# A change to a kernel

A Trainium2 kernel in Tile for eight cores. Each change is traced through the code before it is run; then its result is given, and at the end why.

## The inputs

From the reference program:

~~~python
kernel_name = 'mk_conv_preact_d4_conv_nchw16_r2_52a106'
~~~

The reference program's inputs, by name, type and shape, before any split over the cores:

~~~text
x: bfloat16 [8, 16, 64, 64]
L0_conv_W: bfloat16 [4, 4, 48, 48, 3, 3]
L0_conv_b: bfloat16 [4, 4, 48]
L1_conv_weight: bfloat16 [16, 16, 3, 3]
L2_conv_base_weight: bfloat16 [16, 16, 9, 9]
L2_conv_spline_weight: bfloat16 [16, 16, 9, 9, 8]
L2_conv_spline_scaler: bfloat16 [16, 16, 9, 9]
L2_conv_bias_weight: bfloat16 [16]
L3_conv_combinator: bfloat16 [16, 144]
L3_conv_bias: bfloat16 [16]
~~~

## The kernel

This version passes the check below.

~~~python
import ml_dtypes
import numpy as np
import concourse.bass as bass
import concourse.tile as tile
from concourse import mybir
from concourse.kernels.custom_comms.mesh import tile_mesh_allgather_device
AF = mybir.ActivationFunctionType
ALU = mybir.AluOpType
F32 = mybir.dt.float32
BF = mybir.dt.bfloat16
F16 = mybir.dt.float16
PSUM = bass.MemoryType.PSUM
RIGHT, UP, DOWN = 0, 1, 2
GROUPS = {
    (0, 0): (DOWN, RIGHT), (0, 1): (DOWN, UP, RIGHT), (0, 2): (DOWN, UP, RIGHT), (0, 3): (UP, RIGHT),
    (1, 0): (DOWN, RIGHT), (1, 1): (DOWN, UP, RIGHT), (1, 2): (DOWN, UP, RIGHT), (1, 3): (UP, RIGHT),
    (2, 0): (DOWN, RIGHT), (2, 1): (DOWN, UP, RIGHT), (2, 2): (DOWN, UP, RIGHT), (2, 3): (UP, RIGHT),
    (3, 0): (DOWN,), (3, 1): (DOWN,), (3, 2): (DOWN,), (3, 3): (RIGHT,),
}
BASE = 12
RAWW = 168
NP = 27
SW = 68
def krows(c, r):
    return 64 if c == 0 else 128
def packed(c, r):
    return c == 0 or r == 3
def parity_q(c, r):
    return (c + r + 1) % 2 == 1
def nmask(deltas, force0=()):
    m = np.zeros((128, 4), np.float32)
    for q, d in enumerate(deltas):
        for n in (-1, 0, 1, 2):
            for ys in range(2):
                ok = d is not None and 0 <= n + d + ys <= 2 and (q, n) not in force0
                m[q * 32 + ys * 16:q * 32 + ys * 16 + 16, 2 - n] = float(ok)
    return m
def input_shard_spec():
    return {"x": (("core_a", "core_b", "hbm"), None, None, None)}
def kernel(tc, ins, outs):
    nc = tc.nc
    out = outs[0]
    bfn = ml_dtypes.bfloat16
    def const(arr, name, dt=np.float32):
        return nc.inline_tensor(np.ascontiguousarray(arr.astype(dt)), name=name)
    pi = np.arange(128)
    fconst = np.zeros((128, 280), np.float32)
    fconst[:, 0:128] = (pi[:, None] // 16 == pi[None, :] % 16 // 2) / 8192.0
    fconst[:, 128:256] = (pi[:, None] % 16 // 2 == pi[None, :] % 16 // 2) / 8192.0
    for p in range(128):
        for G in range(2):
            s = 4 * G + p // 32
            fconst[p, 256 + G] = 5.5 - (s + 2)
            v = abs(5.5 - (s + 2))
            fconst[p, 276 + G] = -max(2 - v, 0.0) ** 3
            fconst[p, 278 + G] = -max(1 - v, 0.0) ** 3
    fconst[:, 259] = fconst[:, 277] - 4 * fconst[:, 279]
    fconst[:, 260:264] = nmask([0, 2, 0, 2])
    fconst[:, 264:268] = nmask([0, 0, 2, 2])
    fconst[:, 268:272] = nmask([0, -1, 0, 1], {(3, 0), (3, -1), (3, 2)})
    fconst[:, 272:276] = nmask([0, 0, 0, 0])
    bc = np.zeros((128, 576), np.float32)
    bc[:, 0:128] = np.eye(128)
    for q in range(4):
        for p in range(32):
            bc[q * 32 + p, 128 + np.arange(4) * 32 + p] = 1.0
    for p in range(128):
        bc[p, 448 + p // 16 % 2 * 64 + p % 16 * 4 + p // 32] = 1.0
    bc[0, 256:272] = 1.0
    bc[1, 272:288] = 1.0
    bc[0, 288:352] = -1e30
    bc[1, 352:416] = -1e30
    with (
        tc.tile_pool(name="s", bufs=1) as sp,
        tc.tile_pool(name="w", bufs=2) as wp,
        tc.tile_pool(name="stg", bufs=4) as stg,
        tc.manual_schedule(),
    ):
        cb = sp.tile([128, 576], BF, name="cb")
        cf = sp.tile([128, 280], F32, name="cf")
        xs = sp.tile([128, 512], BF, name="xs")
        xE = sp.tile([128, 8, 64], BF, name="xE")
        xQ = sp.tile([64, 32, 64], BF, name="xQ")
        bsrc = sp.tile([50, 16], BF, name="bsrc")
        raw = sp.tile([128, NP, RAWW], BF, name="raw")
        raw1 = sp.tile([128, RAWW], BF, name="raw1")
        raw3 = sp.tile([128, 48 * 6], BF, name="raw3")
        swt = sp.tile([128, 2, 9, 9, 8], BF, name="swt")
        sct = sp.tile([128, 2, 9, 9], BF, name="sct")
        bwt = sp.tile([128, 2, 9, 9], BF, name="bwt")
        raw2 = sp.tile([128, 3, RAWW], BF, name="raw2")
        warm = sp.tile([128, 1], F32, name="warm")
        expo = sp.tile([128, 1], F32, name="expo")
        x_in = ins["x"]
        xr = x_in[0].rearrange("c (t y) w -> y c t w", y=2)
        Wrow = ins["L0_conv_W"].rearrange("c r (h o) i a b -> (c r h o) (i a b)", h=1)
        def rep8(ap):
            return bass.AP(ap.tensor, ap.offset, [[0, 8]] + [list(a) for a in ap.ap])
        def wload(q, j, delta, p0, p1, eng=nc.sync):
            d0 = BASE - 3 * delta
            eng.dma_start(out=raw[32 * q:32 * q + 32, p0:p1, d0:d0 + 144],
                              in_=Wrow[32 * p0:32 * p1, j * 144:j * 144 + 144].rearrange("(p k) f -> k p f", k=32))
        nc.vector.memset(expo[:], -0.5)
        wz = sp.tile([128, 512], BF, name="wz")
        nc.vector.memset(wz[:], 0.0)
        nc.vector.memset(raw[0:64, 0:6, 0:16], 0.0)
        nc.vector.memset(raw[0:64, 0:6, 150:RAWW], 0.0)
        nc.vector.memset(xQ[:, 0:32:31], 0.0)
        cfd = const(fconst, "cff")
        def cload(eng, p0, p1):
            eng.dma_start(out=cf[:, p0:p1], in_=cfd[:, p0:p1])
        def cbload(eng, p0, p1):
            eng.dma_start(out=cb[:, p0:p1], in_=cbd[:, p0:p1])
        cbd = const(bc, "cbf", bfn)
        nc.sync.dma_start(out=xs[:], in_=x_in[0].rearrange("c (a y) w -> (c a) (y w)", a=8))
        cload(nc.sync, 0, 128)
        nc.scalar.activation(warm[:], expo[:], AF.Silu)
        wload(0, 0, 0, 0, 6)
        wload(1, 0, 2, 0, 6)
        nc.scalar.dma_start(out=xQ[16:32, 0:32], in_=xr[0])
        nc.scalar.dma_start(out=xQ[32:48, 0:32], in_=xr[1])
        cload(nc.sync, 256, 280)
        nc.sync.dma_start(out=xQ[0:16, 1:32], in_=xr[1, :, 0:31])
        nc.sync.dma_start(out=xQ[48:64, 0:31], in_=xr[0, :, 1:32])
        cbload(nc.gpsimd, 0, 128)
        nc.gpsimd.dma_start(out=bsrc[0:48], in_=ins["L0_conv_b"].rearrange("c r (g o) -> (c r g) o", g=3))
        cbload(nc.sync, 128, 576)
        nc.gpsimd.memset(raw[:, 6:NP, 0:16], 0.0)
        nc.gpsimd.memset(raw[:, 6:NP, 150:RAWW], 0.0)
        nc.gpsimd.memset(raw3[:], 0.0)
        nc.gpsimd.memset(raw1[:], 0.0)
        nc.gpsimd.memset(raw2[:], 0.0)
        for c in range(1, 4):
            p0, p1 = 6 * c, 6 * c + 6
            wload(0, 0, 0, p0, p1)
            wload(1, 1, -1, p0, p1)
            wload(2, 2, 0, p0, p1)
            wload(3, 1, 1, p0, p1)
            if c == 1:
                nc.sync.dma_start(out=swt[:].rearrange("p a b c d -> p (a b c d)"),
                                  in_=ins["L2_conv_spline_weight"].rearrange("o (i j) k n s -> (o i) (j k n s)", j=2))
                nc.sync.dma_start(out=sct[:].rearrange("p a b c -> p (a b c)"),
                                  in_=ins["L2_conv_spline_scaler"].rearrange("o (i j) k n -> (o i) (j k n)", j=2))
            if c == 2:
                for q, j, delta in ((0, 0, 0), (1, 1, 0), (2, 0, 2), (3, 1, 2)):
                    d0 = BASE - 3 * delta
                    nc.sync.dma_start(
                        out=raw[32 * q:32 * q + 32, 24:27, d0:d0 + 144],
                        in_=ins["L0_conv_W"][1:4, 3, 0:32].rearrange("c o i a b -> o c (i a b)")[:, :, j * 144:j * 144 + 144])
        nc.sync.dma_start(out=bwt[:].rearrange("p a b c -> p (a b c)"),
                          in_=ins["L2_conv_base_weight"].rearrange("o (i j) k n -> (o i) (j k n)", j=2))
        nc.sync.dma_start(out=bsrc[48:49], in_=ins["L2_conv_bias_weight"].rearrange("(a o) -> a o", a=1))
        nc.sync.dma_start(out=bsrc[49:50], in_=ins["L3_conv_bias"].rearrange("(a o) -> a o", a=1))
        nc.sync.dma_start(out=raw1[:, BASE:BASE + 144], in_=rep8(ins["L1_conv_weight"].rearrange("o i a b -> o (i a b)")))
        nc.sync.dma_start(out=raw3[:, 96:240], in_=rep8(ins["L3_conv_combinator"][:, :]))
        cload(nc.sync, 128, 256)
        xv = x_in[0].rearrange("c (h t y) w -> h y c t w", h=4, y=2)
        for h in range(4):
            for y in range(2):
                nc.sync.dma_start(out=xE[h * 32 + y * 16:h * 32 + y * 16 + 16], in_=xv[h, y])
        ident = cb[:, 0:128]
        repl = cb[:, 128:256]
        edgeE = cb[:, 256:288]
        edgeTop = cb[:, 288:352]
        edgeBot = cb[:, 352:416]
        gmat = cf[:, 128:256]
        perm = cb[:, 448:576]
        slab = {}
        def make_slab(c, r):
            s = sp.tile([128, 34, SW], BF, name=f"slab{c}{r}", tag=f"slab{0 if c == 3 and r < 2 else c}{r}")
            slab[c, r] = s
            k = krows(c, r)
            nc.vector.memset(s[0:k, :, 1:67:65], 0.0)
            nc.vector.memset(s[0:k, 0:2, 2:66], 0.0)
            nc.vector.memset(s[0:k, 32:34, 2:66], 0.0)
            if r == 0 and c > 0:
                nc.gpsimd.memset(s[64:96].rearrange("p a b -> p (a b)").bitcast(mybir.dt.uint32), 0)
        T = sp.tile([128, 3, 2, 2 * NP, 32], BF, name="T")
        def zbuild(k, p0, p1, moff, ns=(-1, 0, 1, 2), act=True):
            z = wp.tile([128, 4, 3, 6, 32], BF, name="z", bufs=2)
            def turn(n):
                a = raw[0:k, p0, BASE + 3 * n:BASE + 3 * n + 1]
                nc.vector.transpose(z[0:k, 2 - n, :, 0:p1 - p0].rearrange("p k a b -> p a k b"),
                                    bass.AP(a.tensor, a.offset, [a.ap[0], [RAWW, p1 - p0], [1, 3], [3, 2], [9, 16]]))
            def move(n):
                rd, yo = (0, 0 - n) if n < 1 else (1, 2 - n)
                dst = T[0:k, :, rd, 2 * p0:2 * p1, 16 * yo:16 * yo + 16]
                src = z[0:k, 2 - n, :, 0:p1 - p0].rearrange("p k a (b c) -> p k (a b) c", b=2)
                mask = cf[0:k, moff + 2 - n:moff + 3 - n]
                if act and n % 2:
                    nc.gpsimd.tensor_scalar(dst, src, mask, None, op0=ALU.mult)
                elif act is True:
                    nc.scalar.activation(dst, src, AF.Copy, scale=mask)
                else:
                    nc.vector.tensor_scalar(dst, src, mask, None, op0=ALU.mult)
            return [(lambda n=n: turn(n), lambda n=n: move(n)) for n in ns]
        def wblock(c, r, g, rd, kx):
            k = krows(c, r)
            it = 2 * (23 + c) + g if (c > 0 and r == 3) else c * 12 + r * 3 + g
            return T[0:k, kx, rd, it]
        def none():
            pass
        def build_e(name, src, base, st_u, st_kx, st_ci, on_pool=False):
            z = sp.tile([128, 4, 3, 32], BF, name="ze" + name)
            t = sp.tile([128, 3, 3, 32], BF, name="te" + name)
            def zero():
                nc.gpsimd.memset(t[:].rearrange("p a b c -> p (a b c)").bitcast(mybir.dt.uint32), 0)
            def turn(bi, yo, n):
                a = src[:, base + n * st_u:base + n * st_u + 1]
                nc.vector.transpose(z[:, 2 - n], bass.AP(a.tensor, a.offset, [a.ap[0], [st_kx, 3], [st_u, 2], [st_ci, 16]]))
            def move(bi, yo, n):
                dst, src_z, mask = t[:, bi, :, 16 * yo:16 * yo + 16], z[:, 2 - n, :, 0:16], cf[:, 274 - n:275 - n]
                if on_pool:
                    nc.gpsimd.tensor_scalar(dst, src_z, mask, None, op0=ALU.mult)
                else:
                    nc.scalar.activation(dst, src_z, AF.Copy, scale=mask)
            blocks = ((0, 0, -1), (1, 0, 1), (1, 1, 0), (2, 1, 2))
            return t, zero, [(lambda i=i: [turn(*b) for b in blocks[i:i + 2]], lambda i=i: [move(*b) for b in blocks[i:i + 2]]) for i in (0, 2)]
        def warm_pe(bank, n):
            for i in range(n):
                nc.tensor.matmul(bank[:, 0:512], wz[:, 0:128], wz[:], start=True, stop=True, skip_group_check=True)
        def residual_stats(name, add, x, parts=None):
            sts = []
            for i in range(2):
                st = sp.tile([128, 2], F32, name=f"st{name}{i}")
                p = slice(256 * i, 256 * i + 256)
                add(i, p, st[:, 0:1])
                if i == 0:
                    nc.scalar.activation(junk2[:, p], x[:, p], AF.Square, accum_out=st[:, 1:2])
                else:
                    nc.vector.scalar_tensor_tensor(junk[:, p], x[:, p], 1.0, x[:, p], op0=ALU.mult, op1=ALU.mult, accum_out=st[:, 1:2])
                sts.append(st)
                if parts is not None:
                    hi, lo = parts
                    nc.vector.tensor_copy(hi[:, p], x[:, p])
                    nc.vector.tensor_tensor(lo[:, p], x[:, p], hi[:, p], op=ALU.subtract)
            return sts
        def gn_start(gp, mat):
            nc.tensor.matmul(gp, mat, epsc[:], start=True, stop=False, skip_group_check=True)
            return gp
        def gn_stats(gp, mat, sts, bank=None, fills=(0, 0)):
            for i, st in enumerate(sts):
                if bank is not None:
                    warm_pe(bank, fills[i])
                nc.tensor.matmul(gp, mat, st[:], start=False, stop=i == len(sts) - 1, skip_group_check=True)
        def gn_rstd(gp, name, mid=()):
            nv = sp.tile([128, 1], F32, name="nv" + name)
            mean = sp.tile([128, 1], F32, name="mean" + name)
            nc.vector.tensor_scalar(nv[:], gp[:, 0:1], gp[:, 0:1], gp[:, 1:2], op0=ALU.mult, op1=ALU.subtract)
            rstd = sp.tile([128, 1], F32, name="rstd" + name)
            nc.vector.tensor_scalar(nv[:], nv[:], -1.0, 1e-5, op0=ALU.mult, op1=ALU.max)
            nc.gpsimd.tensor_tensor(rstd[:], nv[:], expo[:], op=ALU.pow)
            nc.vector.tensor_copy(mean[:], gp[:, 0:1])
            for f in mid:
                f()
            return rstd, mean
        junk = sp.tile([128, 512], BF, name="junk")
        junk2 = sp.tile([128, 512], BF, name="junk2")
        epsc = sp.tile([128, 2], F32, name="epsc")
        nc.vector.memset(epsc[:, 0:1], 0.0)
        nc.vector.memset(epsc[:, 1:2], 1e-5 * 512)
        with (
            tc.tile_pool(name="ps", bufs=5, space=PSUM) as pp,
            tc.tile_pool(name="psx", bufs=2, space=PSUM) as px,
            tc.tile_pool(name="ps1", bufs=1, space=PSUM) as pq,
        ):
            st0 = sp.tile([128, 2], F32, name="st0")
            for cr in ((0, 0), (0, 1), (0, 2), (1, 0)):
                make_slab(*cr)
            nc.vector.tensor_scalar(junk[:], xs[:], 1.0, 0.0, op0=ALU.mult, op1=ALU.add, accum_out=st0[:, 0:1])
            nc.scalar.activation(junk2[:], xs[:], AF.Square, accum_out=st0[:, 1:2])
            small = pq.tile([128, 512], F32, name="small")
            wbank = pp.tile([128, 512], F32, name="bank")
            warm_pe(wbank, 6)
            gp = gn_start(small[:, 0:2], cf[:, 0:128])
            gn_stats(gp, cf[:, 0:128], [st0])
            warm_pe(wbank, 4)
            zA = zbuild(64, 0, 2, 260, (-1, 0), False)
            rstd0, mean0 = gn_rstd(gp, "0")
            for k in range(2):
                for zf in zA:
                    zf[k]()
            brep = sp.tile([48, 8, 16], BF, name="brep")
            nc.vector.tensor_copy(brep[:], bsrc[0:48].unsqueeze(1).to_broadcast([48, 8, 16]))
            bps = small[:, 16:64]
            nc.tensor.matmul(bps, brep[:].rearrange("p a b -> p (a b)"), ident[0:48, 0:48], start=True, stop=True)
            warm_pe(wbank, 3)
            nb0 = sp.tile([128, 1], F32, name="nb0")
            nc.vector.scalar_tensor_tensor(nb0[:], mean0[:, 0:1], -1.0, rstd0[:], op0=ALU.mult, op1=ALU.mult)
            s00 = slab[0, 0]
            def norm(eng, p, a, b):
                dst, src, sc, bi = s00[p, 1 + a:1 + b, 2:66], xQ[p, a:b], rstd0[p], nb0[p]
                if eng is nc.scalar:
                    eng.activation(dst, src, AF.Identity, scale=sc, bias=bi)
                else:
                    eng.tensor_scalar(dst, src, sc, bi, op0=ALU.mult, op1=ALU.add)
            norm(nc.scalar, slice(0, 64), 1, 11)
            norm(nc.gpsimd, slice(0, 48), 31, 32)
            norm(nc.vector, slice(0, 64), 0, 1)
            nc.vector.memset(s00[0:16, 1:2, 2:66], 0.0)
            norm(nc.vector, slice(0, 64), 11, 31)
            bias = sp.tile([128, 48], F32, name="bias")
            nc.vector.tensor_copy(bias[:], bps)
            zB = zbuild(64, 2, 6, 260, (-1, 0), "mixed")
            for k in range(2):
                for zf in zB:
                    zf[k]()
            bcell = sp.tile([128, 48], F32, name="bcell")
            def read_idx(c, r, rd):
                return (1 if parity_q(c, r) else 0) + rd
            V, P, A, D = nc.vector, nc.gpsimd, nc.scalar, nc.sync
            def targets(c, r, g):
                if g == UP:
                    d = (c + 1, r - 1)
                    base = 2 if parity_q(*d) else 1
                    return [(d, 1, base, (V, V, V, V)), (d, 3, base - 1, (P, P, V, V))]
                d = (c + 1, r) if g == RIGHT else (c, r + 1)
                if d[0] == 0:
                    return [(d, 0, 1, (V, V, V, V)), (d, 1, 0, (A, A, V, V) if r == 0 else (A, V, V, V))]
                e = (P, V, P, V) if (c, r, g) == (0, 0, RIGHT) else (V, V, A, P) if c == 3 else (D, D, D, D) if g == RIGHT and (c, r) not in ((1, 3), (2, 2), (2, 3)) else (V, V, V, V)
                if d[1] == 3:
                    q = 0 if g == RIGHT else 1
                    return [(d, q, 1, (V, V, V, V) if c == 3 else e), (d, q + 2, 0, (A, P, A, P) if c == 3 else (P, P, V, V) if e[0] is V else e)]
                return [(d, 0 if g == RIGHT else 2, 1, e)]
            def place(c, r, g, src, p0, n, ch, half=None):
                for d, q, base, engs in targets(c, r, g):
                    eng = engs[ch]
                    if half is not None:
                        eng = (((V, V, V, V), (V, V, V, A)) if q < 3 and d[1] < 3 else ((V, V, V, V), (V, V, V, V)) if q < 3 else ((V, P, V, P), (V, A, P, A)))[half][ch]
                    lo = max(base + p0, 0)
                    hi = min(base + p0 + n, 34)
                    sk = lo - base - p0
                    dst, val = slab[d][32 * q:32 * q + 32, lo:hi, 2:66], src[:, sk:sk + hi - lo]
                    if eng is D and n == 8:
                        continue
                    if eng is D:
                        eng.dma_start(out=dst, in_=val)
                    elif eng is A:
                        eng.copy(dst, val)
                    else:
                        eng.tensor_copy(dst, val)
            fin = [None]
            rstage = [sp.tile([128, 8, SW], BF, name=f"rstage{i}") for i in range(4)]
            def slabs_a():
                for q in range(3):
                    p = slice(32 * q, 32 * q + 32)
                    nc.vector.tensor_copy(bcell[p, 0:16], bias[p, 0:48].rearrange("p (c g) -> p g c", g=3)[:, (DOWN, UP, RIGHT)[q]])
                for cr in ((0, 3), (1, 1)):
                    make_slab(*cr)
                for t in rstage:
                    nc.vector.memset(t[:, :, 0:2], 0.0)
                    nc.vector.memset(t[:, :, 66:68], 0.0)
            def slabs_b():
                for cr in ((1, 2), (1, 3)):
                    make_slab(*cr)
            def rounds(c, r, g, split=False):
                k, X = krows(c, r), slab[c, r]
                outq = not parity_q(c, r)
                last = (c, r) == (3, 3)
                halves = ((0, 4), (4, 8)) if split else ((0, 8),)
                banks = [small, px.tile([128, 256], F32, name="xbank")] if last else [pp.tile([128, 512], F32, name="bank") for _ in halves]
                bank = banks[0]
                steps = [(rd, kx) for rd in range(1 if packed(c, r) else 2) for kx in range(3)]
                it = c * 12 + r * 3 + g
                rowwise = any(e[0] is D for *_, e in targets(c, r, g))
                if not last:
                    if rowwise:
                        full = rstage[0]
                        rstage.append(rstage.pop(0))
                        s = full[:, :, 2:66]
                    else:
                        s = stg.tile([128, 8, 64], BF, name="stage", bufs=6)[:]
                if outq:
                    nc.tensor.matmul(bank[0:32, 0:64], edgeE[0:k], edgeTop[0:k], start=True, stop=False, skip_group_check=True)
                for (a, b), bk in zip(halves, banks):
                    for st, (rd, kx) in enumerate(steps):
                        for q in range(4):
                            i = read_idx(c, r, rd) + 8 * q
                            nc.tensor.matmul(bk[32 * q:32 * q + 32, 0:64 * (b - a)], wblock(c, r, g, rd, kx), X[0:k, i + a:i + b, 1 + kx:65 + kx],
                                             start=(st == 0 and not (outq and q == 0 and a == 0)), stop=(st == len(steps) - 1), skip_group_check=True)
                if last:
                    fin[:] = banks
                    return
                for (a, b), bk in zip(halves, banks):
                    nc.scalar.activation(s[:, a:b], bk[:, 0:64 * (b - a)].rearrange("p (a b) -> p a b", b=64), AF.Relu, bias=bias[:, it:it + 1])
                    if rowwise:
                        for d, q, base, engs in targets(c, r, g):
                            if engs[0] is D:
                                for k in range(4):
                                    D.dma_start(out=slab[d][32 * q:32 * q + 32, base + 8 * k:base + 8 * k + 8].rearrange("p i w -> p (i w)"),
                                                in_=full[32 * k:32 * k + 32].rearrange("p i w -> p (i w)"))
                    for q in range(4):
                        place(c, r, g, s[32 * q:32 * q + 32, a:b], 8 * q + a, b - a, q, a // 4 if split else None)
            def extras(c, r):
                k, X = krows(c, r), slab[c, r]
                gs = [g for g in (DOWN, UP, RIGHT) if g in GROUPS[c, r]]
                bank = px.tile([128, 256], F32, name="xbank")[:, 0:64]
                steps = [(rd, kx) for rd in range(1 if packed(c, r) else 2) for kx in range(3)]
                for g in gs:
                    q = (DOWN, UP, RIGHT).index(g)
                    nc.tensor.matmul(bank[32 * q:32 * q + 32], edgeE[0:k], edgeBot[0:k], start=True, stop=False, skip_group_check=True)
                for st, (rd, kx) in enumerate(steps):
                    for g in gs:
                        q = (DOWN, UP, RIGHT).index(g)
                        i = read_idx(c, r, rd) + 32
                        nc.tensor.matmul(bank[32 * q:32 * q + 32], wblock(c, r, g, rd, kx), X[0:k, i:i + 1, 1 + kx:65 + kx],
                                         start=False, stop=(st == len(steps) - 1), skip_group_check=True)
                s = stg.tile([128, 1, 64], BF, name="xstage", bufs=6)
                qs = [(DOWN, UP, RIGHT).index(g) for g in gs]
                if len(gs) == 3:
                    nc.scalar.activation(s[0:96, 0], bank[0:96], AF.Relu, bias=bcell[0:96, c * 4 + r:c * 4 + r + 1])
                else:
                    for q in qs:
                        nc.scalar.activation(s[32 * q:32 * q + 32, 0], bank[32 * q:32 * q + 32], AF.Relu, bias=bcell[32 * q:32 * q + 32, c * 4 + r:c * 4 + r + 1])
                for g, q in zip(gs, qs):
                    place(c, r, g, s[32 * q:32 * q + 32], 32, 1, 3)
            xb = sp.tile([128, 512], F32, name="xb")
            negb = sp.tile([128, 1], F32, name="negb")
            b23 = sp.tile([128, 2], F32, name="b23")
            b2, b3 = b23[:, 0:1], b23[:, 1:2]
            brow = sp.tile([50, 2, 8, 16], BF, name="brow")
            def late_rows():
                nc.vector.tensor_copy(brow[:, 0], bsrc[:].unsqueeze(1).to_broadcast([50, 8, 16]))
                nc.vector.tensor_copy(brow[:, 1].rearrange("p a b -> p (a b)").rearrange("p (y o h) -> p y o h", y=2, h=4), bsrc[:].unsqueeze(1).unsqueeze(3).to_broadcast([50, 2, 16, 4]))
            def late_sum():
                for i, b in ((0, b2), (1, b3)):
                    nc.tensor.matmul(small[:, 64 + i:65 + i], brow[:, i].rearrange("p a b -> p (a b)"), ident[0:50, 48 + i:49 + i], start=True, stop=True, skip_group_check=True)
                nc.vector.tensor_copy(b23[:], small[:, 64:66])
            def x_plus_bias():
                nc.vector.tensor_scalar(xb[:], xE[:].rearrange("p a b -> p (a b)"), bias[:, 45:46], None, op0=ALU.add)
                nc.vector.tensor_scalar(negb[:], bias[:, 45:46], -1.0, None, op0=ALU.mult)
            swp = sp.tile([128, 2, 9, 9, 8], F32, name="swp")
            red = sp.tile([128, 9, 2, 9], F32, name="red")
            redb = sp.tile([128, 9, 2, 9], BF, name="redb")
            dsw = nc.dram_tensor("dsw", [9, 2, 128, 18], BF)
            def spl_mul(j):
                nc.gpsimd.tensor_tensor(swp[:, j].rearrange("p k n s -> p (k n) s"), swt[:, j].rearrange("p k n s -> p (k n) s"),
                                        sct[:, j].rearrange("p k n -> p (k n)").unsqueeze(2).to_broadcast([128, 81, 8]), op=ALU.mult)
            def spl_red(j, a, b):
                nc.vector.tensor_reduce(red[:, a:b, j], swp[:, j, :, :, a:b].rearrange("p k n s -> p s n k"), axis=mybir.AxisListType.X, op=ALU.add)
            def spl_base():
                for j in range(2):
                    nc.vector.tensor_reduce(red[:, 8, j], bwt[:, j].rearrange("p k n -> p n k"), axis=mybir.AxisListType.X, op=ALU.add)
            def spl_scale():
                nc.vector.tensor_scalar(redb[:, 0:8], red[:, 0:8], -1.0 / 6.0, None, op0=ALU.mult)
                nc.vector.tensor_copy(redb[:, 8], red[:, 8])
                for i in range(2):
                    nc.sync.dma_start(out=dsw[:, i].rearrange("s p e -> p s e"), in_=redb[:].rearrange("p s a b -> p s (a b)"))
            def spl_load():
                da = dsw[:]
                nc.sync.dma_start(out=raw2[:, 0:2, BASE:BASE + 144], in_=bass.AP(da.tensor, da.offset, [[144, 128], [4 * 4608, 2], [1, 144]]))
                nc.sync.dma_start(out=raw2[:, 2, BASE:BASE + 144], in_=bass.AP(da.tensor, da.offset + 8 * 4608, [[0, 4], [144, 32], [1, 144]]))
            te1, zero1, w1 = build_e("1", raw1, BASE + 8, -3, -1, 9)
            te3, zero3, w3 = build_e("3", raw3, 96, 48, 16, 1)
            t2 = [build_e(f"2{i}", raw2[:, i], BASE, 3, 1, 9, i == 2) for i in range(3)]
            bd3 = sp.tile([128, 3, 3, 128], BF, name="bd3")
            of3 = sp.tile([128, 2, 3, 128], BF, name="of3")
            of1 = sp.tile([128, 2, 3, 128], BF, name="of1")
            of2 = sp.tile([128, 2, 3, 128], BF, name="of2")
            def of_fill(of, te, wrap):
                nc.gpsimd.memset(of[:].rearrange("p a b c -> p (a b c)").bitcast(mybir.dt.uint32), 0)
                for q in range(4):
                    p = slice(32 * q, 32 * q + 32)
                    for o, bi, dq in ((0, 0, 1), (1, 2, -1)):
                        if 0 <= q + dq < 4 or wrap:
                            c0 = 32 * ((q + dq) % 4)
                            nc.gpsimd.tensor_copy(of[p, o, :, c0:c0 + 32], te[p, bi])
            def bd3_zero():
                nc.gpsimd.memset(bd3[:].rearrange("p a b c -> p (a b c)").bitcast(mybir.dt.uint32), 0)
                nc.gpsimd.memset(of3[:].rearrange("p a b c -> p (a b c)").bitcast(mybir.dt.uint32), 0)
            def bd3_fill(q):
                p = slice(32 * q, 32 * q + 32)
                def cols(ap, h):
                    return ap.rearrange("p k (y c h) -> p k y c h", y=2, h=4)[:, :, :, :, h]
                def halves(ap):
                    return ap.rearrange("p k (y c) -> p k y c", y=2)
                for bi in range(3):
                    nc.gpsimd.tensor_copy(cols(bd3[p, bi], q), halves(te3[p, bi]))
                if q < 3:
                    nc.gpsimd.tensor_copy(cols(of3[p, 0], q + 1), halves(te3[p, 0]))
                if q > 0:
                    nc.gpsimd.tensor_copy(cols(of3[p, 1], q - 1), halves(te3[p, 2]))
            FS = {}
            def fs_pads():
                for key, cr, col in (((0, 0), (0, 2), 276), ((0, 1), (0, 3), 278), ((1, 0), (1, 0), 259)):
                    f = FS[key] = sp.tile([128, 34, 66], F16, name=f"fs{key[0]}{key[1]}", tag=f"slab{cr[0]}{cr[1]}")
                    v0 = cf[:, col:col + 1]
                    nc.vector.tensor_copy(f[:, 0:34:33, :], v0.unsqueeze(2).to_broadcast([128, 2, 66]))
                    nc.vector.tensor_copy(f[:, 1:33, 0:66:65], v0.unsqueeze(2).to_broadcast([128, 32, 2]))
            def slabs2():
                for r in range(4):
                    make_slab(2, r)
            def slabs3():
                for r in range(4):
                    make_slab(3, r)
            def rest(*fs):
                return [(lambda: [f() for f in fs], none)]
            zeros = [zero1, zero3, t2[0][1], t2[1][1], t2[2][1]]
            prepv = (rest(slabs_a) + zbuild(128, 6, 9, 268) + rest(slabs_b) + rest(slabs2) + zbuild(128, 9, 11, 268) + zbuild(128, 12, 15, 268)
                     + zbuild(128, 24, 27, 264, (-1, 0))
                     + rest(slabs3) + zbuild(128, 15, 17, 268) + zbuild(128, 19, 23, 268)
                     + rest(lambda: spl_red(0, 0, 4), lambda: spl_red(0, 4, 8)) + rest(lambda: spl_red(1, 0, 4), lambda: spl_red(1, 4, 8))
                     + rest(spl_base, spl_scale) + w1 + w3
                     + rest(fs_pads) + rest(x_plus_bias, late_rows))
            plan = [((0, 0), "D", 0), ((0, 0), "R", 1), ((0, 1), "D", 2), ((0, 1), "x", 0), ((0, 1), "U", 2), ((0, 1), "R", 1),
                    ((0, 2), "D", 2), ((0, 2), "U", 1), ((1, 0), "D", 1), ((1, 0), "x", 1), ((0, 2), "R", 2), ((1, 0), "R", 2),
                    ((0, 3), "U", 2), ((0, 3), "x", 0), ((1, 1), "D", 1), ((1, 1), "U", 1), ((0, 3), "R", 1), ((1, 1), "R", 2),
                    ((1, 2), "D", 1), ((1, 2), "x", 0), ((2, 0), "D", 1), ((1, 2), "U", 1), ((2, 0), "R", 1), ((1, 2), "R", 2),
                    ((1, 3), "U", 2), ((2, 1), "D", 2), ((2, 1), "x", 0), ((2, 1), "U", 2), ((1, 3), "R", 2), ((2, 1), "R", 2),
                    ((2, 2), "D", 2), ((3, 0), "D", 2), ((3, 0), "x", 0), ((2, 2), "U", 1), ((2, 3), "x", 0), ((2, 3), "U", 0), ((2, 2), "R", 0),
                    ((3, 1), "D", 0), ((2, 3), "R", 0), ((3, 2), "x", 0), ((3, 2), "D", 0), ((3, 3), "R", 0)]
            pool = {16: [lambda: spl_mul(0)], 17: [lambda: spl_mul(1)], 19: zeros[:2], 21: zeros[2:], 18: [bd3_zero], 30: [spl_load],
                    29: [lambda: of_fill(of1, te1, True)]}
            for i, (cr, what, n) in enumerate(plan):
                for f, _ in prepv[:n]:
                    f()
                if cr == (3, 1):
                    late_sum()
                if i in (2, 6):
                    warm_pe(pp.tile([128, 512], F32, name="bank"), 5 if i == 2 else 3)
                if cr in ((3, 2), (3, 3)):
                    warm_pe(pp.tile([128, 512], F32, name="bank"), 2 if what == "x" else 0 if what == "D" else 5)
                if what == "x":
                    if not parity_q(*cr):
                        extras(*cr)
                else:
                    rounds(*cr, {"D": DOWN, "U": UP, "R": RIGHT}[what], split=(cr, what) in (((3, 1), "D"), ((3, 2), "D"), ((3, 3), "R")))
                for _, f in prepv[:n]:
                    f()
                for f in pool.get(i, ()):
                    f()
                prepv = prepv[n:]
            assert not prepv, len(prepv)
            tu = sp.tile([128, 3, 3, 32], BF, name="tu")
            x1 = sp.tile([128, 512], F32, name="x1")
            st1 = residual_stats("1", lambda i, p, st: nc.vector.scalar_tensor_tensor(x1[:, p], fin[i][:, 0:256], negb[:], xb[:, p], op0=ALU.max, op1=ALU.add, accum_out=st), x1)
        def padded(name):
            s = sp.tile([128, 8, 66], BF, name=name)
            nc.gpsimd.memset(s[:, :, 0:66:65], 0.0)
            return s
        h1, h2, h3 = padded("h1"), padded("h2"), padded("h3")
        def econv_quarter(dst, H, bd, of, i):
            lo, hi = 2 * i, 2 * i + 2
            def mm(lhs, a, b, bi, kx):
                nc.tensor.matmul(dst[:, 64 * (a - lo):64 * (b - lo)], lhs, H[:, (a + bi - 1) % 8:(b + bi - 2) % 8 + 1, kx:kx + 64], start=False, stop=False, skip_group_check=True)
            for kx in range(3):
                mm(bd[:, 1, kx], lo, hi, 1, kx)
            for kx in range(3):
                mm(bd[:, 0, kx], max(lo, 1), hi, 0, kx)
                mm(bd[:, 2, kx], lo, min(hi, 7), 2, kx)
                if i == 0:
                    mm(of[:, 0, kx], 0, 1, 0, kx)
                if i == 3:
                    mm(of[:, 1, kx], 7, 8, 2, kx)
        def pairs_of(dst, a, b):
            if isinstance(dst, list):
                dst, a, b = dst[a // 4], a % 4, a % 4 + b - a
            return dst[:, 64 * a:64 * b]
        def econv_t(dst, H, te, of, first, last):
            def part(a, b):
                return pairs_of(dst, a, b)
            def tap(q, bi, kx, a, b, start=False):
                mm(part(a, b)[32 * q:32 * q + 32], te[32 * q:32 * q + 32, bi, kx],
                   H[32 * q:32 * q + 32, a + bi - 1:b + bi - 1, kx:kx + 64], start=start, stop=False, skip_group_check=True)
            mm = nc.tensor.matmul
            for a, b in ((0, 4), (4, 8)) if isinstance(dst, list) else ((0, 8),):
                for kx in (1, 0, 2):
                    for q in range(4):
                        tap(q, 1, kx, a, b, first and kx == 1)
                for kx in range(3):
                    for q in range(4):
                        tap(q, 0, kx, max(a, 1), b)
                    for q in range(4):
                        tap(q, 2, kx, a, min(b, 7))
                for kx in range(3):
                    if a == 0:
                        mm(part(0, 1), of[:, 0, kx], H[:, 7:8, kx:kx + 64], start=False, stop=False, skip_group_check=True)
                    if b == 8:
                        mm(part(7, 8), of[:, 1, kx], H[:, 0:1, kx:kx + 64], start=False, stop=last and kx == 2, skip_group_check=True)
        def v3(ap):
            return ap.rearrange("p (a b) -> p a b", b=64)
        with (
            tc.tile_pool(name="pe", bufs=1, space=PSUM) as pe,
            tc.tile_pool(name="pq2", bufs=1, space=PSUM) as pq,
        ):
            small = pq.tile([128, 16], F32, name="small")
            wbank = pe.tile([128, 512], F32, name="wbank")
            def accs(name):
                return [pe.tile([128, 256], F32, name=f"acc{name}{i}", tag=f"acc{i}") for i in range(2)]
            def gn(i, sts, fill, fills=(0, 0), mid=()):
                gp = gn_start(small[:, 2 * i:2 * i + 2], gmat)
                gn_stats(gp, gmat, sts, wbank, fills)
                warm_pe(wbank, fill)
                return gn_rstd(gp, str(i), mid)
            def neg_mean(mean, rstd, name):
                nb = sp.tile([128, 1], F32, name="nb" + name)
                nc.vector.scalar_tensor_tensor(nb[:], mean[:, 0:1], -1.0, rstd[:], op0=ALU.mult, op1=ALU.mult)
                return nb
            def normed(H, x, rstd, mean, nb):
                nc.scalar.activation(H[:, 0:3, 1:65], v3(x[:, 0:192]), AF.Identity, scale=rstd[:], bias=nb[:])
                nc.vector.tensor_scalar(H[:, 3:8, 1:65], v3(x[:, 192:512]), mean[:, 0:1], rstd[:], op0=ALU.subtract, op1=ALU.mult)
            rstd1, mean1 = gn(1, st1, 6, mid=[f for f, _ in t2[2][2]])
            nb1 = neg_mean(mean1, rstd1, "1")
            normed(h1, x1, rstd1, mean1, nb1)
            nc.vector.tensor_copy(h1[:, :, 0:1], h1[:, :, 64:65])
            nc.vector.tensor_copy(h1[:, :, 65:66], h1[:, :, 1:2])
            for i in (0, 1):
                for f, _ in t2[i][2]:
                    f()
            for i in (2, 0, 1):
                for _, f in t2[i][2]:
                    f()
                if i == 2:
                    of_fill(of2, t2[2][0], False)
            acc1 = accs("1")
            econv_t(acc1, h1, te1, of1, True, True)
            x2 = sp.tile([128, 512], F32, name="x2")
            x2h = sp.tile([128, 512], BF, name="x2h")
            x2l = sp.tile([128, 512], BF, name="x2l")
            st2 = residual_stats("2", lambda i, p, st: nc.vector.scalar_tensor_tensor(x2[:, p], acc1[i][:], 1.0, x1[:, p], op0=ALU.mult, op1=ALU.add, accum_out=st), x2, (x2h, x2l))
            XR = pe.tile([128, 4, 512], F32, name="XR")
            rstd2, mean2 = gn(2, st2, 0, (1, 1))
            nc.gpsimd.tensor_scalar(tu[:].rearrange("p a b c -> p (a b c)"), t2[0][0][:].rearrange("p a b c -> p (a b c)"), -4.0, None, op0=ALU.mult)
            m25 = sp.tile([128, 1], F32, name="m25")
            nc.vector.tensor_scalar(m25[:], mean2[:, 0:1], -2.5, None, op0=ALU.mult)
            for src, s in ((x2h, True), (x2l, False)):
                warm_pe(wbank, 0 if s else 1)
                for h in range(4):
                    p = slice(32 * h, 32 * h + 32)
                    nc.tensor.matmul(XR[:, h], repl[p], src[p], start=s, stop=not s)
            warm_pe(wbank, 14)
            scl = sp.tile([128, 1], F32, name="scl")
            nc.vector.tensor_scalar(scl[:], rstd2[:], 2.5, None, op0=ALU.mult)
            bG = sp.tile([128, 2], F32, name="bG")
            for G in range(2):
                nc.vector.scalar_tensor_tensor(bG[:, G:G + 1], m25[:], rstd2[:], cf[:, 256 + G:257 + G], op0=ALU.mult, op1=ALU.add)
            nb2 = neg_mean(mean2, rstd2, "2")
            vt, ut, wt = {}, {}, {}
            def feat_v(G, j):
                v = vt[G, j] = sp.tile([128, 1024], F16, name=f"v{G}{j}", tag=f"slab2{2 * G + j}")
                nc.scalar.activation(v[:].rearrange("p (h c) -> p h c", h=4), XR[:, :, 256 * j:256 * j + 256], AF.Abs, scale=scl[:], bias=bG[:, G:G + 1])
            def feat_uw(G, j):
                v = vt[G, j]
                u = ut[G, j] = wp.tile([128, 1024], F16, name="u") if G == 0 else sp.tile([128, 1024], F16, name=f"u1{j}", tag=f"slab1{2 + j}")
                w = wt[G, j] = wp.tile([128, 1024], F16, name="w")
                nc.vector.tensor_scalar(w[:], v[:], 2.0, 2.0, op0=ALU.min, op1=ALU.subtract)
                nc.vector.tensor_scalar(u[:], v[:], 1.0, 1.0, op0=ALU.min, op1=ALU.subtract)
                wt[G, j, 2] = wp.tile([128, 1024], F16, name="w2")
                ut[G, j, 2] = wp.tile([128, 1024], F16, name="u2") if G == 0 else sp.tile([128, 1024], F16, name=f"u21{j}", tag=f"slab3{2 + j}")
            def square(k, G, j, eng):
                t = (wt, ut)[k]
                if eng is nc.scalar:
                    eng.activation(t[G, j, 2][:], t[G, j][:], AF.Square, scale=2.0 if (G, k) == (1, 1) else 1.0)
                else:
                    assert (G, k) != (1, 1)
                    eng.tensor_tensor(t[G, j, 2][:], t[G, j][:], t[G, j][:], op=ALU.mult)
            def quads(ap):
                return ap.rearrange("p (h e w) -> p h e w", h=4, e=4)
            def rows_of(f, j):
                return f[:, 1:33, 1:65].rearrange("p (h e) w -> p h e w", e=8)[:, :, 4 * j:4 * j + 4]
            def feat_3(k, G, j):
                t = (wt, ut)[k]
                dst = rows_of(FS[G, k], j) if G == 0 else quads(t[G, j][:])
                nc.vector.tensor_tensor(dst, quads(t[G, j, 2][:]), quads(t[G, j][:]), op=ALU.mult)
            def feat_diff(j):
                nc.vector.tensor_tensor(rows_of(FS[1, 0], j), quads(wt[1, j][:]), quads(ut[1, j][:]), op=ALU.subtract)
            base2 = pe.tile([128, 512], F32, name="base2", tag="wbank")
            acc2 = accs("2")
            def spline(dst, k, G, parts, first=False):
                te = tu if k else t2[G][0]
                for bi, a, b in parts:
                    for kx in range(3):
                        for h in range(4):
                            i = 8 * h + bi
                            p = slice(32 * h, 32 * h + 32)
                            nc.tensor.matmul(pairs_of(dst, a, b)[p], te[:, bi, kx], FS[G, k][:, i + a:i + b, kx:kx + 64],
                                             start=first and bi == 1 and kx == 0, stop=False, skip_group_check=True)
            A, P, V = nc.scalar, nc.gpsimd, nc.vector
            feat_v(0, 0)
            feat_uw(0, 0)
            feat_v(0, 1)
            nc.scalar.activation(h2[:, :, 1:65], v3(x2[:]), AF.Silu, scale=rstd2[:], bias=nb2[:])
            square(1, 0, 0, P)
            feat_uw(0, 1)
            square(0, 0, 0, V)
            square(0, 0, 1, A)
            square(1, 0, 1, P)
            feat_v(1, 0)
            feat_v(1, 1)
            feat_3(0, 0, 0)
            feat_3(0, 0, 1)
            feat_uw(1, 0)
            square(1, 1, 0, A)
            square(0, 1, 0, A)
            feat_3(1, 0, 0)
            feat_uw(1, 1)
            square(0, 1, 1, P)
            square(1, 1, 1, A)
            feat_3(1, 0, 1)
            feat_3(1, 1, 0)
            feat_3(0, 1, 0)
            feat_diff(0)
            feat_3(1, 1, 1)
            feat_3(0, 1, 1)
            feat_diff(1)
            for q in range(4):
                bd3_fill(q)
            econv_t(base2, h2, t2[2][0], of2, True, False)
            every_tap = [(bi, 0, 8) for bi in (1, 0, 2)]
            spline(base2, 0, 0, every_tap)
            spline(base2, 1, 0, every_tap)
            x2b = sp.tile([128, 512], F32, name="x2b")
            nc.vector.scalar_tensor_tensor(x2b[:], base2[:], b2, x2[:], op0=ALU.add, op1=ALU.add)
            spline(acc2, 0, 1, ((1, 0, 4), (0, 1, 4), (2, 0, 3)), True)
            spline(acc2, 0, 1, ((0, 0, 1), (2, 3, 4)))
            spline(acc2, 0, 1, ((1, 4, 8), (0, 4, 8), (2, 4, 8)), True)
            x3 = sp.tile([128, 512], F32, name="x3")
            x3h = sp.tile([128, 512], BF, name="x3h")
            x3l = sp.tile([128, 512], BF, name="x3l")
            st3 = residual_stats("3", lambda i, p, st: nc.vector.scalar_tensor_tensor(x3[:, p], acc2[i][:], 1.0, x2b[:, p], op0=ALU.mult, op1=ALU.add, accum_out=st), x3)
            nc.scalar.copy(x3h[:], x3[:])
            XR3 = pe.tile([128, 4, 512], F32, name="XR3", tag="XR")
            acc3 = [a[:, 0:128] for a in accs("3")]
            acc3.append(pe.tile([128, 512], F32, name="acc32", tag="wbank")[:, 0:128])
            acc3.append(XR3[:, 2, 0:128])
            wbank = XR3[:, 0]
            warm_pe(wbank, 2)
            gp3 = gn_start(small[:, 6:8], gmat)
            gn_stats(gp3, gmat, st3)
            warm_pe(wbank, 2)
            rstd3, mean3 = gn_rstd(gp3, "3", [lambda: nc.vector.tensor_tensor(x3l[:], x3[:], x3h[:], op=ALU.subtract)])
            for x3p in (x3h, x3l):
                for i in range(4):
                    nc.tensor.matmul(acc3[i], perm, x3p[:, 128 * i:128 * i + 128], start=x3p is x3h, stop=False, skip_group_check=True)
            warm_pe(wbank, 1)
            nb3 = neg_mean(mean3, rstd3, "3")
            normed(h3, x3, rstd3, mean3, nb3)
            ys = [sp.tile([64, 2, 2, 64], BF, name=f"y{i}") for i in range(4)]
            for i in range(4):
                econv_quarter(acc3[i], h3, bd3, of3, i)
                for yo in range(2):
                    p = slice(64 * yo, 64 * yo + 64)
                    dst, src = ys[i][:, :, yo], v3(acc3[i][p])
                    if i % 2 == 0:
                        nc.scalar.activation(dst, src, AF.Identity, bias=b23[p, 1:2])
                    else:
                        nc.vector.tensor_scalar(dst, src, b23[p, 1:2], None, op0=ALU.add)
        ov = out.rearrange("n c (h y) w -> (c h) n (y w)", h=4)
        every = [sp.tile([64, 8, 512], BF, name=f"every{i}") for i in range(2)]
        with tc.collective(replica_groups=[list(range(8))], shared_outs=[e[:] for e in every], sems=4) as cc:
            for i in range(4):
                cc.remote_dma_broadcast_einops(every[i // 2][:, :, 256 * (i % 2):256 * (i % 2) + 256], ys[i][:].rearrange("p a b c -> p (a b c)"),
                                               remote_sem=cc.sems[i], repeat="R p f -> S p R f")
            for i in range(4):
                cc.wait_inc(cc.sems[i], 16, acquire=[every[i // 2][:]])
        for i in range(2):
            nc.sync.dma_start(out=ov[:, :, 512 * i:512 * i + 512], in_=every[i][:])
~~~

## The check

Each version is built for the chip and then run in the instruction-level simulator with its race detector on. The run must end, and the outputs must be finite and agree with the reference within bounds. A version can fail by a data race, a semaphore race, a deadlock, NaN or inf, wrong values, a read of memory that it has not written, or a refusal by the build. The simulator fills memory that was never written with NaN and refuses most reads of bytes that still belong to an earlier tile. Tile gives a tile its slot at its first write; tiles of one tag take their slots in the order in which the code first writes them, while other ready work may be reordered; a deadlock over slots is found when the kernel is built. The race detector takes semaphore waits and drains, with what follows from them, as order. Queue order serves between TensorE's matmuls and transposes, except in the row-tile case below; on another engine it does not order a compute instruction's write after an earlier compute instruction's read, whatever the distance. It also counts as data races, when nothing orders them, two engines on one PSUM bank and 32-partition quadrant, reads included; two matmuls from different row tiles of one tiling mode into one bank and quadrant; and two Pool instructions in which different Q7 cores both read or both write the same 16 partitions, the cores being counted from each operand's start partition. A wait on an engine's compute instruction covers its earlier compute instructions. Most reads of SBUF or PSUM bytes last written under another tensor's name are refused, padding included.

## Change 1, to the kernel above

~~~diff
--- before.py
+++ after.py
@@ -248,8 +248,7 @@
             mean = sp.tile([128, 1], F32, name="mean" + name)
             nc.vector.tensor_scalar(nv[:], gp[:, 0:1], gp[:, 0:1], gp[:, 1:2], op0=ALU.mult, op1=ALU.subtract)
             rstd = sp.tile([128, 1], F32, name="rstd" + name)
-            nc.vector.tensor_scalar(nv[:], nv[:], -1.0, 1e-5, op0=ALU.mult, op1=ALU.max)
-            nc.gpsimd.tensor_tensor(rstd[:], nv[:], expo[:], op=ALU.pow)
+            nc.gpsimd.tensor_scalar(rstd[:], nv[:], 1e-5, -0.5, op0=ALU.abs_max, op1=ALU.pow)
             nc.vector.tensor_copy(mean[:], gp[:, 0:1])
             for f in mid:
                 f()
@@ -509,7 +508,7 @@
                     ((1, 3), "U", 2), ((2, 1), "D", 2), ((2, 1), "x", 0), ((2, 1), "U", 2), ((1, 3), "R", 2), ((2, 1), "R", 2),
                     ((2, 2), "D", 2), ((3, 0), "D", 2), ((3, 0), "x", 0), ((2, 2), "U", 1), ((2, 3), "x", 0), ((2, 3), "U", 0), ((2, 2), "R", 0),
                     ((3, 1), "D", 0), ((2, 3), "R", 0), ((3, 2), "x", 0), ((3, 2), "D", 0), ((3, 3), "R", 0)]
-            pool = {16: [lambda: spl_mul(0)], 17: [lambda: spl_mul(1)], 19: zeros[:2], 21: zeros[2:], 18: [bd3_zero], 30: [spl_load],
+            pool = {16: [lambda: spl_mul(0)], 17: [lambda: spl_mul(1)], 19: zeros[:2], 20: zeros[2:], 24: [bd3_zero], 30: [spl_load],
                     29: [lambda: of_fill(of1, te1, True)]}
             for i, (cr, what, n) in enumerate(plan):
                 for f, _ in prepv[:n]:
~~~

### Trace

1. The diff, hunk by hunk.
 - Hunk 1, `gn_rstd`: two instructions go, the vector `tensor_scalar(nv, nv, -1.0, 1e-5, mult, max)` and the Pool `tensor_tensor(rstd, nv, expo, pow)`. One Pool `tensor_scalar(rstd, nv, 1e-5, -0.5, abs_max, pow)` comes in. Buffers: `nv`, `rstd`, `expo`, each [128, 1] fp32 in SBUF.
 - Hunk 2, `pool`: `zeros[2:]` moves from plan index 21 to 20, and `bd3_zero` from 18 to 24. Buffers: `t` of the three t2 blocks, `bd3`, `of3`.

2. Hunk 1, arithmetic. The kept line computes `nv = gp0*gp0 - gp1`, that is mean² − (E[x²] + eps), since `epsc` column 1 holds 1e-5*512 and enters through the first matmul of the group. Check of the eps: `mat` is 1/8192 over 16 matching rows, so 16 · 512e-5 / 8192 = 1e-5. So nv = −(var + 1e-5). The old path negated it, clamped at 1e-5 and raised it to −0.5. The new path takes abs_max(nv, 1e-5) = max(|nv|, 1e-5) = var + 1e-5, then pow −0.5.

3. Question: does a sign or clamp case differ? If rounding made nv slightly positive, the old path would give 1e-5 and the new one max(nv, 1e-5). With inputs drawn for a network and group statistics over 8192 elements, variance is far above 1e-5, so neither clamp acts. If `abs_max` took the larger magnitude but kept the sign, pow of a negative would give NaN. The name, as an ALU op, denotes max(|a|, |b|), and the result is positive. The Trainium skill does not say how Pool implements abs_max; the printed lines give no ground for another reading.

4. Hunk 1, legality. GpSimd cannot reach PSUM, as the Trainium skill's PSUM page states; `nv` and `rstd` are SBUF tiles, and `gp` is read by the vector lines only. Both scalars are immediates, fp32. Pool already runs `tensor_scalar` with op0 mult and `pow` in `tensor_tensor`. The op pair abs_max then pow is arithmetic with arithmetic, with no bitwise mixing. No refusal shows.

5. Hunk 1, order. `nv` is written by vector, read by Pool: Tile sees the RAW and puts in a wait. The in-place vector rewrite of `nv` goes with its own dependency. `mean` copies from PSUM `gp` on vector, as before, after a vector read. `expo` is still read by `nc.scalar.activation(warm[:], expo[:], AF.Silu)`, so the tile keeps a writer and a reader. `rstd` has one writer, and its readers on scalar, vector and Pool wait on it. For Pool, each core reads and writes its own 16 partitions, both operands starting at partition 0.

6. Hunk 2, `zeros[2:]`. `zeros` is `[zero1, zero3, t2[0][1], t2[1][1], t2[2][1]]`; index 2 onward is the three t2 zero fills. The t2 `move` lines that write `t` run after the plan, in `rstd1` mid and later. Index 20 is still earlier than those; the key 20 was not in use, so no dict entry is overwritten. Keys now: 16, 17, 19, 20, 24, 30, 29.

7. Hunk 2, `bd3_zero` at 24. Its memsets write `bd3` and `of3`, each allocated by `sp.tile` with its own name and no shared tag. Writers that must follow: `bd3_fill(q)`, called after the features; readers `econv_quarter` later still. Plan has 42 entries, index 0 to 41, so 24 is met. Widths: bd3 is 3·3·128 = 1152 bf16, even, so the uint32 bitcast stays whole; of3 is 768.

8. Question: does the move upset slot order or delay Pool until a deadlock? With bufs=1 and distinct tags, first writes of `bd3`, `of3` and the t blocks wait on no release. Index 24 is `((1, 3), "U", 2)`; its Pool work includes copies and masked moves. `manual_schedule` keeps written order, the memsets need nothing but their turn in Pool's written order, and every use of what they write stands later, so a cycle through them is unlikely. The `spl_red` reads depend on `spl_mul` at 16 and 17, which stay put and precede.

9. Question: do `te1`, `te3` keep zero before move? `zeros[:2]` stays at 19; w1 and w3 come late in `prepv`, near its end, after `spl_base`. Counting n to index 19 gives 0+1+2+0+2+1+2+1+1+1+2+2+2+0+1+1+1+2+1+0 = 23. Entries before w1: 1+4+1+1+4+4+2+1+4+4+1+1+1 = 29. So w1 starts after index 19, and the zero fill precedes its moves. Closed.

10. Weighing. No buffer changes size, no wait lacks a producer, and the moved memsets precede every write they must precede. The riskiest new access is the Pool abs_max/pow on `nv`; the line `nc.vector.tensor_scalar(nv[:], gp[:, 0:1], ...)` writes it in full, and Tile orders the pair. What remains is whether the ALU pair is accepted on Pool. The forecast is a pass.

Verdict before the run: it passes the check (chance of passing: 88 in 100).

### Result

The version was refused by the build.

~~~text
AssertionError: tensor_scalar on nc.gpsimd: op0=abs_max and op1=pow must each be one of bypass, add, subtract, mult, max, min, is_equal, is_gt, is_ge, is_le, is_lt, the Pool engine's TENSOR_SCALAR op set (neuron-cc: NCC_IXCG966 "Instruction engine check failed (Pool)"; a bit-vector op pair is a Vector-engine-only form there, NCC_IBIR766). not_equal and the bit-vector ops run on nc.vector.tensor_scalar; divide, pow, mod and abs_max on neither engine's tensor_scalar
~~~

## Trying a fix

The build refuses a `tensor_scalar` on `nc.gpsimd` with op0=abs_max and op1=pow. Pool's set for that instruction holds bypass, add, subtract, mult, max, min and five comparisons; the message places pow and abs_max on neither engine's `tensor_scalar`. The line set off by hunk 1 is `nc.gpsimd.tensor_scalar(rstd[:], nv[:], 1e-5, -0.5, ...)` in `gn_rstd`, and no other printed `tensor_scalar` uses either op. Moving it to vector would be refused too. A repair can turn `nv`, which is −(var + 1e-5), positive with listed ops, and raise it to −0.5 through `tensor_tensor`, the form the first kernel built with `expo`. Mult by −1.0 then max with 1e-5 does the first on Pool, so the vector instruction that the change removed stays removed.

~~~diff
--- before.py
+++ after.py
@@ -249,5 +249,6 @@
             nc.vector.tensor_scalar(nv[:], gp[:, 0:1], gp[:, 0:1], gp[:, 1:2], op0=ALU.mult, op1=ALU.subtract)
             rstd = sp.tile([128, 1], F32, name="rstd" + name)
-            nc.gpsimd.tensor_scalar(rstd[:], nv[:], 1e-5, -0.5, op0=ALU.abs_max, op1=ALU.pow)
+            nc.gpsimd.tensor_scalar(rstd[:], nv[:], -1.0, 1e-5, op0=ALU.mult, op1=ALU.max)
+            nc.gpsimd.tensor_tensor(rstd[:], rstd[:], expo[:], op=ALU.pow)
             nc.vector.tensor_copy(mean[:], gp[:, 0:1])
             for f in mid:
~~~

Mult and max are in the printed Pool set, and the pow `tensor_tensor` built before, so the refusal should go and the values match the first kernel. Pool now writes `rstd` twice, but both instructions start at partition 0, so each core meets only its own partitions, and Tile sees the dependency. The moved memsets in `pool` could hide a second fault; they still precede their fills and moves, so a pass is likely. Chance of passing: 90 in 100.

The patched version was refused by the build.

~~~text
(StreamTranspose: I-233)Source Kernel "test_kernel:timed_kernel"File "kernel.py",line 183 [INTERNAL_ERROR] [NCC_IXCG824] StreamTranspose src pattern num_elem must be 1 - Please open a support ticket at https:/issues/new. You may also be able to obtain more information using the 'XLA_IR_DEBUG' and 'XLA_HLO_DEBUG' environment variables.
~~~

### A second try, on top of the first

The Pool refusal is gone; another fault that it hid shows. The back end refuses a StreamTranspose, I-233, because a num_elem of its source pattern must be 1. Counted from the imports, line 183 is the `nc.vector.transpose` in `turn` of `zbuild`. Its source has four free dims: `[RAWW, p1 - p0]`, `[1, 3]`, `[3, 2]`, `[9, 16]`, the first of 2 to 4 cells. The transposes of `build_e` have three, so the refused dim is likely the fourth. No line of the change touches this one, and why the first kernel built with it is not shown. A repair can drop one dim for every `zbuild` call: one transpose per cell, 96 elements into `z[0:k, 2 - n, :, i]`, is the form of `build_e` and moves the same blocks.

~~~diff
--- before.py
+++ after.py
@@ -180,7 +180,8 @@
             z = wp.tile([128, 4, 3, 6, 32], BF, name="z", bufs=2)
             def turn(n):
-                a = raw[0:k, p0, BASE + 3 * n:BASE + 3 * n + 1]
-                nc.vector.transpose(z[0:k, 2 - n, :, 0:p1 - p0].rearrange("p k a b -> p a k b"),
-                                    bass.AP(a.tensor, a.offset, [a.ap[0], [RAWW, p1 - p0], [1, 3], [3, 2], [9, 16]]))
+                for i in range(p1 - p0):
+                    a = raw[0:k, p0 + i, BASE + 3 * n:BASE + 3 * n + 1]
+                    nc.vector.transpose(z[0:k, 2 - n, :, i],
+                                        bass.AP(a.tensor, a.offset, [a.ap[0], [1, 3], [3, 2], [9, 16]]))
             def move(n):
                 rd, yo = (0, 0 - n) if n < 1 else (1, 2 - n)
~~~

Every source pattern now has three free dims, as in `build_e`, and each cell's three blocks of 32 land where the single transpose put them, so values and slot order stay. The new risks are a larger count of vector instructions, and a reading of the message that rests on a likely dim. A pass is somewhat more likely than not. Chance of passing: 66 in 100.

The patched version passed the check.

The pass bears out mult, max and the Pool `tensor_tensor` pow, and that one transpose per cell is accepted; the patched version was not run on a chip. The patch cures the fault for the check. It gives up the single Pool instruction and the batched transpose. "another fault that it hid" and the fourth dim as its cause are a guess: the first kernel passed with that line, and no run isolates the split.

## Why change 1 failed

Two refusals showed. The first is a rule of engine, instruction form and op together, and it comes from the build's message: a Pool `tensor_scalar` takes neither the power nor the absolute maximum. Either one alone would have been refused, and the message bars both from the vector engine's `tensor_scalar` too. Before the change these lines were protected because the power stood in a `tensor_tensor`, a form outside that rule, and the sign and clamp used listed ops. The message reports no fault of values, and the pair was never run.

The second came from the back end, on the source pattern of a StreamTranspose. The printed runs do not yield its full rule. The first kernel holds the same four-dim source in `turn` and passed, so four free dims are not refused in every version. What the runs bear out is narrower: with three free dims per transpose, as in `build_e`, the version is accepted. Why the refusal appeared after the first patch is not shown.

On a chip. The build refuses this version, so no program exists and nothing reaches a chip.

The trace in hindsight. Step 4 went wrong. It wrote "The op pair abs_max then pow is arithmetic with arithmetic, with no bitwise mixing. No refusal shows", taking `pow` in a Pool `tensor_tensor` and `mult` in a Pool `tensor_scalar` as leave for both ops in a `tensor_scalar`. The printed code hinted at the limit: every other Pool `tensor_scalar` uses only `mult` or `mult` with `add`, and the old code filled a whole tile `expo` with −0.5 to reach `pow` through `tensor_tensor`.

Step 10 named the acceptance of the pair as what remained, then still forecast a pass.

Step 9 counted rightly: `w1` starts at index 24, after the fill at 19.

Two details of the trace were false, without changing its conclusions. Step 6 put t2 `move` calls in the `mid` of `rstd1`, but `mid=[f for f, _ in t2[2][2]]` runs only the turns, and the moves follow later. Step 8 gave index 24 masked moves on Pool, but the moves there are those of `w1`, which run on `nc.scalar`.

No step looked at the transposes, and the diff gave no reason to: it leaves `turn` as it was. The second hunk stands unchanged in the patched version, which passed, so its moves bring no fault that the check finds there.

To carry over. When a change writes or rewrites a `tensor_scalar`, check each of its two ops against the set allowed for that engine and that instruction form, and note that divide, pow, mod and abs_max are in neither the Pool nor the vector engine's set; acceptance of `pow` in a Pool `tensor_tensor` says nothing of `tensor_scalar`.
